# A change to a kernel

A Trainium2 kernel in Tile. Each change is traced through the code before it is run; then its result is given, and at the end why.

## The inputs

The reference program's inputs, by name, type and shape:

~~~text
x: float32 [4096, 512]
adj: int32 [4096, 4096]
L0_gnn_W: float32 [8, 512, 64]
L0_gnn_a: float32 [8, 128, 1]
L1_gnn_W1: float32 [8, 512, 64]
L1_gnn_a1: float32 [8, 128]
L1_gnn_Wo: float32 [512, 512]
L1_gnn_ao: float32 [1024]
L1_gnn_lin1_w: float32 [512, 1024]
L1_gnn_lin1_b: float32 [1024]
L1_gnn_lin2_w: float32 [1024, 512]
L1_gnn_lin2_b: float32 [512]
~~~

## The kernel

This version passes the check below. Parts that the changes do not touch are left out, as marked.

~~~python
import math
from contextlib import ExitStack
import concourse.bass as bass
import concourse.tile as tile
from concourse import mybir
from concourse.bass import ts
from concourse.masks import make_identity
from concourse._compat import with_exitstack
F32 = mybir.dt.float32
BF16 = mybir.dt.bfloat16
I32 = mybir.dt.int32
U8 = mybir.dt.uint8
# ... lines 13 to 16 left out
PSUM = bass.MemoryType.PSUM
DRAM = bass.MemoryType.DRAM
P = 128
N = 4096
F = 512
NT = N // P
NB = 512
NBLK = N // NB
NJ = NB // P
FC = F // P
G = 2
MG = 8
HID = 1024
HC = HID // P
HF = F // 2
ALPHA = 0.2
EPS = 1e-5
BIAS = -127.0
HS = 8
# ... lines 36 to 46 stand in the diff
def tail(lam, k):
    p = math.exp(-lam)
    for i in range(k):
        p *= lam / (i + 1)
    total = 0.0
    for i in range(k, k + 60):
        total += p
        p *= lam / (i + 1)
    return total
class Part:
    def __init__(self, t, lo, hi, last):
        self.t, self.lo, self.hi, self.last = t, lo, hi, last
        top = t * P
        r = 3 if t == 0 else 1
        self.segs = []
        j = lo
        while j < hi:
            lim = min(hi, (j // 1024 + 1) * 1024)
            lam, k = 0.0, j
            while k < lim:
                more = lam + rate(top, k)
                if k - j >= 8 * r and tail(more, 8 * r) > 3e-7:
                    break
                lam, k = more, k + 1
            if 0 < lim - k < 8:
                k = lim - 8
            self.segs.append((j, k - j, r))
            j = k
        lam = sum(rate(top, j) for j in range(lo, hi))
        k = 8
        while tail(lam, k) > 2e-6:
            k += 8
        self.k = k
        lams = [
            sum(rate(n, j) for n in range(top + h * HN, top + (h + 1) * HN) for j in range(lo, hi))
            for h in range(2)
        ]
        room = lambda lam: math.ceil((lam + 4.2 * math.sqrt(lam)) / P)
        self.n = room(sum(lams))
# ... lines 86 to 92 stand in the diff
        size = min(max(1, round(self.n / steps / 2)), GC // 2)
        for _ in range(steps - 1):
            assert a + size <= self.off and b - size >= self.chunks[0]
            out.append(([(a, size), (b - size, size)], list(range(size)), list(range(size, 2 * size))))
            a, b = a + size, b - size
        assert b - a <= GC
        out.append((
            [(a, b - a)],
            list(range(min(self.chunks[0], b) - a)),
            list(range(max(self.off, a) - a, b - a)),
        ))
        return out
# ... lines 105 to 111 stand in the diff
        self.aug = heads > 1
        self.width = dim + 1 if self.aug else dim
@with_exitstack
def dense_path(
    ctx: ExitStack,
    tc: tile.TileContext,
    x: bass.AP,
    adj: bass.AP,
    adj_t: bass.AP,
# ... lines 121 to 131 left out
):
# ... lines 133 to 135 left out
    st2 = Stage("l2", 1, 512, dest_first=True)
    const = ctx.enter_context(tc.tile_pool(name="const", bufs=1))
    dram = ctx.enter_context(tc.tile_pool(name="dram", bufs=1, space=DRAM))
    ident = const.tile([P, P], F32, name="ident")
    make_identity(nc, ident)
    ones = const.tile([P, P], F32, name="ones")
    nc.gpsimd.memset(ones, 1.0)
    eps = const.tile([P, 1], F32, name="eps")
    nc.gpsimd.memset(eps, EPS)
    mask_d = dram.tile([N, N], U8, name="mask_d")
    mask_t_d = dram.tile([NBLK, P, NT, NB], I8, name="mask_t_d")
    x1_d = dram.tile([N, F], F32, name="x1_d")
    for st in (st0, st1, st2):
        hs = st.heads
        st.h_d = dram.tile([N, hs * st.width], F32, name=f"h_{st.name}")
        st.d_row = dram.tile([hs * NT, P], F32, name=f"drow_{st.name}")
        st.u_row = dram.tile([hs * NT, P], F32, name=f"urow_{st.name}")
        st.v_row = dram.tile([hs * NT, P], F32, name=f"vrow_{st.name}")
        st.s = const.tile([P, hs, NT], F32, name=f"s_{st.name}")
        st.d = const.tile([P, hs, NT], F32, name=f"d_{st.name}")
        st.d2 = const.tile([P, hs, NT], F32, name=f"d2_{st.name}")
    def row_of(rows, h, lo, n):
        flat = rows.rearrange("a b -> (a b)")
        return flat[h * N + lo : h * N + lo + n].partition_broadcast(P)
    def load_projection(pool, st, w, a):
# ... lines 161 to 165 left out
        with tc.tile_pool(name=f"wload_{st.name}", bufs=2) as wp:
            for side in range(2):
                ab = wp.tile([P, hs, dm], F32, name="ab")
                nc.sync.dma_start(ab, a[:, ts(side, dm)].partition_broadcast(P))
                at = side if st.dest_first else 1 - side
                for c in range(FC):
                    prod = wp.tile([P, hs, dm], F32, name="prod")
                    nc.vector.tensor_mul(prod, w_sb[:, c], ab)
                    nc.vector.tensor_reduce(wa[:, c, at, :], prod, AX.X, OP.add)
# ... lines 175 to 183 left out
        ph = ps.tile([P, hs, dm], F32, name="ph")
# ... lines 185 to 196 left out
    def to_rows(sb, ps, cols, rows, hs):
        flat = cols.rearrange("p h t -> p (h t)")
        total = hs * NT
        for lo in range(0, total, P):
            n = min(P, total - lo)
            pr = ps.tile([P, P], F32, name="pr")
            nc.tensor.transpose(pr[:n, :], flat[:, lo : lo + n], ident)
            rsb = sb.tile([P, P], F32, name="rsb")
            nc.vector.tensor_copy(rsb[:n, :], pr[:n, :])
            nc.sync.dma_start(rows[lo : lo + n, :], rsb[:n, :])
    def row_shifts(st, first):
        hs = st.heads
        with tc.tile_pool(name=f"mx_{st.name}", bufs=1) as big, tc.tile_pool(
            name=f"mx2_{st.name}", bufs=2
        ) as sb, tc.tile_pool(name=f"mxp_{st.name}", bufs=2, space=PSUM) as ps:
# ... lines 212 to 214 left out
            for h in range(hs):
                t = big.tile([P, N], F32, name=f"db{h}")
                nc.sync.dma_start(t, row_of(st.d_row, h, 0, N))
# ... lines 218 to 220 left out
                db.append(t)
                dmin.append(lo)
            mx = big.tile([P, hs, NT], F32, name="mx")
            for t in range(NT):
                mk = sb.tile([P, N], U8, name="mk")
                if first:
                    raw = sb.tile([P, N], I32, name="raw")
# ... lines 228 to 232 left out
                for h in range(hs):
                    junk = big.tile([P, N], BF16, name="junk")
# ... lines 235 to 241 left out
            for h in range(hs):
                nc.vector.scalar_tensor_tensor(
                    z[:, h], mx[:, h], dmin[h], st.s[:, h], op0=OP.add, op1=OP.add
# ... lines 245 to 259 left out
    def column_sums(pool, ps, st, hsb):
# ... lines 261 to 263 left out
        for lo in range(0, w, step):
            pc = ps.tile([P, step], F32, name="pc")
            for c in range(NT):
                nc.tensor.matmul(
                    pc, ones, hsb[:, c, lo : lo + step], start=(c == 0), stop=(c == NT - 1)
# ... lines 269 to 271 left out
    def load_mask(pool, stage, b, first):
        tiles = []
        for g in range(NT // MG):
            mk = pool.tile([P, MG, NB], I8, name="mkt", bufs=6 if first else 5)
            if first:
# ... lines 277 to 292 left out
            tiles.append(mk)
        return tiles
    def weights(sb, st, masks, h, b):
# ... lines 296 to 299 left out
        for c in range(0, NT, G):
            lg = sb.tile([P, G, NB], F32, name="lg")
            for i in range(G):
                low = sb.tile([P, NB], F32, name="low")
                nc.scalar.activation(low, vb, AF.Identity, bias=st.d2[:, h, c + i : c + i + 1])
                nc.vector.scalar_tensor_tensor(
                    lg[:, i, :], ub, st.d[:, h, c + i : c + i + 1], low, op0=OP.add, op1=OP.max
                )
            mk = masks[c // MG][:, c % MG : c % MG + G, :]
            nc.vector.scalar_tensor_tensor(lg, lg, 0.0, mk, op0=OP.min, op1=OP.add)
            pw = sb.tile([P, G, NB], F32, name="pw")
            nc.scalar.activation(pw, lg, AF.Exp)
            yield c, pw
    def elu(sb, t):
        ex = sb.tile([P, F], F32, name="ex")
        nc.vector.tensor_scalar_min(ex, t, 0.0)
        nc.scalar.activation(ex, ex, AF.Exp)
        nc.vector.scalar_tensor_tensor(t, ex, -1.0, t, op0=OP.add, op1=OP.max)
    def layernorm(sb, tiles, dst):
        mv = sb.tile([P, NJ, 2], F32, name="mv")
        for j in range(NJ):
# ... lines 321 to 323 left out
        sd = sb.tile([P, NJ], F32, name="sd")
        nc.scalar.activation(sd, mv[:, :, 1], AF.Sqrt, bias=eps)
        nc.vector.reciprocal(sd, sd)
        for j in range(NJ):
# ... lines 328 to 330 left out
    def heads_attention(st, first, nxt, proj_of, finish):
        hs, dm, w = st.heads, st.dim, st.width
        with ExitStack() as pools:
            big = pools.enter_context(tc.tile_pool(name=f"big_{st.name}", bufs=1))
            proj = load_projection(big, nxt, *proj_of)
            sb = pools.enter_context(tc.tile_pool(name=f"sb_{st.name}", bufs=2))
            wk = pools.enter_context(tc.tile_pool(name=f"wk_{st.name}", bufs=3))
            pacc = pools.enter_context(tc.tile_pool(name=f"acc_{st.name}", bufs=2, space=PSUM))
            ps = pools.enter_context(tc.tile_pool(name=f"ps_{st.name}", bufs=1, space=PSUM))
            hsb = load_h(big, st)
            cs = column_sums(big, ps, st, hsb).rearrange("p (h w) -> p h w", h=hs)
            for b in range(NBLK):
                masks = load_mask(sb, sb, b, first)
                num = big.tile([P, NJ, hs, w], F32, name="num")
                for h in range(hs):
                    acc = pacc.tile([w, NB], F32, name="acc")
                    for c, pw in weights(wk, st, masks, h, b):
# ... lines 348 to 357 left out
                    po = pacc.tile([P, NJ, P], F32, name="po")
                    for j in range(NJ):
                        nc.tensor.transpose(po[:, j, :w], ot[:, ts(j, P)], ident[:w, :w])
                    nc.scalar.copy(num[:, :, h, :], po[:, :, :w])
                o = big.tile([P, NJ, F], F32, name="o")
                for j in range(NJ):
# ... lines 364 to 367 left out
                    nc.gpsimd.tensor_mul(fix, cs, none[:, :, None].to_broadcast([P, hs, w]))
# ... lines 369 to 371 left out
                    nc.gpsimd.tensor_mul(
                        o[:, j, :].rearrange("p (h o) -> p h o", h=hs),
                        nj[:, :, :dm],
                        rd[:, :, None].to_broadcast([P, hs, dm]),
                    )
                finish(sb, o, b)
                for j in range(NJ):
                    project(sb, ps, nxt, proj, o[:, j, :], b * NJ + j)
    def finish0(sb, o, b):
        for j in range(NJ):
            xr = sb.tile([P, F], F32, name="xr")
            nc.sync.dma_start(xr, x[ts(b * NJ + j, P), :])
            nc.gpsimd.tensor_add(o[:, j, :], o[:, j, :], xr)
        tiles = [o[:, j, :] for j in range(NJ)]
        layernorm(sb, tiles, tiles)
        for j in range(NJ):
            nc.sync.dma_start(x1_d[ts(b * NJ + j, P), :], tiles[j])
    def finish1(sb, o, b):
        for j in range(NJ):
            elu(sb, o[:, j, :])
    with tc.tile_pool(name="pre1", bufs=1) as big, tc.tile_pool(name="pre", bufs=3) as sb, \
            tc.tile_pool(name="prep", bufs=2, space=PSUM) as ps:
        proj = load_projection(big, st0, w0, a0)
        for t in range(NT):
            xr = sb.tile([P, F], F32, name="xr")
            nc.sync.dma_start(xr, x[ts(t, P), :])
            project(sb, ps, st0, proj, xr, t)
    row_shifts(st0, first=True)
    heads_attention(st0, True, st1, (w1, a1), finish0)
    row_shifts(st1, first=False)
    heads_attention(st1, False, st2, (wo, ao), finish1)
    st = st2
    row_shifts(st, first=False)
    with tc.tile_pool(name="big_l2", bufs=1) as big, tc.tile_pool(name="sb_l2", bufs=2) as sb, \
            tc.tile_pool(name="wk_l2", bufs=2) as wk, \
            tc.tile_pool(name="acc_l2", bufs=1, space=PSUM) as pacc, \
            tc.tile_pool(name="ps_l2", bufs=1, space=PSUM) as ps:
# ... lines 409 to 430 left out
        for b in range(NBLK):
# ... lines 432 to 451 left out
            nc.vector.scalar_tensor_tensor(rd, none, float(N), den, op0=OP.mult, op1=OP.add)
            nc.vector.reciprocal(rd, rd)
            ht = big.tile([P, FC, NB], F32, tag="ht", name="ht")
            for c in range(FC):
                g = ht[:, c, :]
                nc.vector.scalar_tensor_tensor(
                    g, none, cs[:, c : c + 1], acc[c], op0=OP.mult, op1=OP.add
# ... lines 459 to 469 left out
            y = big.tile([P, NJ, F], F32, tag="ht", name="y")
            for j in range(NJ):
                xr = sb.tile([P, F], F32, name="xr")
                nc.sync.dma_start(xr, x1_d[ts(b * NJ + j, P), :])
                nc.gpsimd.tensor_add(xr, xr, l2b)
                p2 = ps.tile([P, F], F32, name="pc")
# ... lines 476 to 480 left out
            tiles = [y[:, j, :] for j in range(NJ)]
            layernorm(sb, tiles, tiles)
            for j in range(NJ):
                nc.sync.dma_start(out[ts(b * NJ + j, P), :], tiles[j])
@with_exitstack
def sparse_path(
    ctx: ExitStack,
# ... lines 488 to 502 left out
):
    nc = tc.nc
    pts = parts()
    for n, p in enumerate(pts):
        p.first = sum(q.n for q in pts[:n])
        p.at = sum(q.blocks for q in pts[:n])
    total = sum(p.n for p in pts)
    blocks_ = sum(p.blocks for p in pts)
    most = max(p.blocks for p in pts)
# ... lines 512 to 514 left out
    const = ctx.enter_context(tc.tile_pool(name="sconst", bufs=1))
    dram = ctx.enter_context(tc.tile_pool(name="sdram", bufs=1, space=DRAM))
# ... lines 517 to 521 left out
    ones = const.tile([P, 1], F32, name="s_ones")
    nc.gpsimd.memset(ones, 1.0)
    share = const.tile([P, 1], F32, name="s_share")
    nc.gpsimd.memset(share, 1.0 / N)
# ... lines 526 to 538 left out
    class Stage2:
        def __init__(self, name, heads, dim, dest_first):
            self.name, self.heads, self.dim, self.dest_first = name, heads, dim, dest_first
            self.row = F + heads if heads > 1 else F + 2
            self.part = HF + heads // 2
            self.wide = HF + heads
            self.table = dram.tile([N + 1, self.row], F32, name=f"table_{name}")
            self.s = const.tile([P, NT, heads], F32, name=f"ss_{name}")
            self.s3 = const.tile([P, NT, 2, 3, heads], BF16, name=f"s3_{name}")
            self.xparts = const.tile([P, FC, NT], F32, name=f"xparts_{name}")
    st0 = Stage2("t0", 8, 64, dest_first=False)
    st1 = Stage2("t1", 8, 64, dest_first=True)
    st2 = Stage2("t2", 1, 512, dest_first=True)
    x1_d = dram.tile([N, F], F32, name="sx1_d")
    def load_projection(pool, st, w, a):
        hs, dm = st.heads, st.dim
        st.w = pool.tile([P, FC, 2, st.wide], F32, name=f"sw_{st.name}")
        for c in range(FC):
            for j in range(2):
                mine = st.w[:, c, j, :HF]
                if hs > 1:
                    nc.sync.dma_start(
                        mine.rearrange("p (k o) -> p k o", o=dm),
                        w[ts(j, hs // 2), ts(c, P), :].rearrange("k f o -> f k o"),
                    )
                else:
                    nc.sync.dma_start(mine, w[0, ts(c, P), ts(j, HF)])
        with tc.tile_pool(name=f"swload_{st.name}", bufs=2) as wp:
            for side in range(2):
                ab = wp.tile([P, hs, dm], F32, name="sab")
                nc.sync.dma_start(ab, a[:, ts(side, dm)].partition_broadcast(P))
                d = (side == 1) == st.dest_first
                for c in range(FC):
# ... lines 572 to 575 left out
                    if hs > 1:
                        at = HF if d else HF + hs // 2
                        nc.vector.tensor_reduce(
                            st.w[:, c, :, at : at + hs // 2],
                            prod.rearrange("p j (h d) -> p j h d", d=dm), AX.X, OP.add,
                        )
                    else:
                        nc.vector.tensor_reduce(st.w[:, c, int(d), HF:], prod, AX.XY, OP.add)
    def turn_in(sb, ps, st, src, t):
# ... lines 585 to 588 left out
        for c in range(FC):
            nc.scalar.activation(
                xt[:, c, :], pt[:, c, :], AF.Copy, accum_out=st.xparts[:, c, t : t + 1]
            )
        return xt
    def project_in(ps, st, columns, n=P):
        halves = []
        for j in range(2):
            ph = ps.tile([P, st.wide], F32, name="ph")
            for c in range(FC):
                nc.tensor.matmul(ph[:n], columns(c), st.w[:, c, j], start=(c == 0), stop=(c == FC - 1))
            halves.append(ph)
        return halves
    def project_out(sb, st, halves, t, n=P):
        hs = st.heads
        hrow = sb.tile([P, F + HS], F32, name="hrow")[:n, : st.row]
        if hs == 1:
            nc.scalar.copy(hrow[:, 0:1], ones[:n])
        for j, ph in enumerate(halves):
# ... lines 608 to 610 left out
        nc.sync.dma_start(st.table[t * P : t * P + n, :], hrow)
        st.hrow = hrow
# ... lines 613 to 617 left out
    def split_s(sb, st, lo, n):
        shape = [P, n, 2, st.heads]
        s2 = sb.tile([P, 8, 2, HS], F32, name="s2")[:, :n, :, : st.heads]
        nc.vector.tensor_tensor(
            s2,
            st.s[:, lo : lo + n, None, :].to_broadcast(shape),
            half[:, None, :, None].to_broadcast(shape),
            op=OP.mult,
        )
        part = st.s3[:, lo : lo + n]
        nc.vector.tensor_copy(part[:, :, :, 0, :], s2)
        nc.vector.tensor_sub(s2, s2, part[:, :, :, 0, :])
        nc.vector.tensor_copy(part[:, :, :, 1, :], s2)
        nc.vector.tensor_sub(part[:, :, :, 2, :], s2, part[:, :, :, 1, :])
    def project_mean(sb, ps, st):
        mean = sb.tile([P, FC], F32, name="mean")
        nc.vector.tensor_reduce(mean, st.xparts, AX.X, OP.add)
        nc.vector.tensor_scalar_mul(mean, mean, 1.0 / N)
        project_out(sb, st, project_in(ps, st, lambda c: mean[:, c : c + 1], 1), NT, 1)
    def mean_of_all_but(pool, ps, st, t):
        rest = pool.tile([P, 2, FC], F32, name="rest_mean")
        for i, (lo, hi) in enumerate(((0, t), (t + 1, NT))):
            if lo < hi:
                nc.vector.tensor_reduce(rest[:, i], st.xparts[:, :, lo:hi], AX.X, OP.add)
            else:
                nc.vector.memset(rest[:, i], 0.0)
        nc.vector.tensor_add(rest[:, 0], rest[:, 0], rest[:, 1])
        nc.vector.tensor_scalar_mul(rest[:, 0], rest[:, 0], 1.0 / N)
        halves = project_in(ps, st, lambda c: rest[:, 0, c : c + 1], 1)
        mrow = pool.tile([1, F + HS], F32, name="mrow")[:, : st.row]
        if st.heads == 1:
            nc.scalar.copy(mrow[:, 0:1], ones[:1])
        for j, ph in enumerate(halves):
            part = HF + st.heads // 2 if st.heads > 1 else HF + j
            at = j * st.part if st.heads > 1 else 1 + j * HF
            nc.scalar.copy(mrow[:, at : at + part], ph[:1, :part])
        return mrow
    def finish_mean(ps, st, mrow):
        lo = 0 if st.heads > 1 else 1
        mid = st.row // 2
        for a, b in ((lo, mid), (mid, st.row)):
            pm = ps.tile([P, st.wide], F32, name="ph")
            nc.tensor.matmul(pm[:1, : b - a], share, st.hrow[:, a:b], start=True, stop=True)
            nc.vector.tensor_add(mrow[:, a:b], mrow[:, a:b], pm[:1, : b - a])
        nc.sync.dma_start(st.table[N : N + 1, :], mrow)
    def edge_constants(big):
# ... lines 664 to 668 left out
        places = big.tile([P, N // KW, P], BF16, name="places")
# ... lines 670 to 672 left out
        for w in range(1, N // KW):
            nc.gpsimd.memset(places[64:65, w], w * KW / 8192)
        iota_e = big.tile([P, most * P], F32, name="iota_e")
        nc.gpsimd.iota(iota_e, [[1, most * P]], base=0, channel_multiplier=0, allow_small_or_imprecise_dtypes=True)
# ... lines 677 to 687 left out
        before = big.tile([P, P], F32, name="before")
# ... lines 689 to 693 left out
        after = big.tile([P, P], F32, name="after")
# ... lines 695 to 700 left out
        for i, value in enumerate((-8192.0, 2.0**-14 - 1.0)):
            tile_ = big.tile([P, 1], F32, name=f"value{i}")
            nc.gpsimd.memset(tile_, value)
            values.append(tile_)
        def by_parts(name, of, rows=slice(0, P), rest=None):
            out_ = big.tile([P, len(pts)], F32, name=name)
            if rest is not None:
                nc.gpsimd.memset(out_, rest)
            v = 0
            while v < len(pts):
                e = v
                while e < len(pts) and of(pts[e]) == of(pts[v]):
                    e += 1
                nc.gpsimd.memset(out_[rows, v:e], float(of(pts[v])))
                v = e
            return out_
        others = slice(HN, P)
        mids = by_parts("mids", lambda p: 0.5 - p.chunks[1] * P, others, 0.5)
        ends_at = by_parts("ends_at", lambda p: -p.n * P, others, 0.0)
        return frac, places, iota_e, iota_k, row1, own_b, before, values, mids, ends_at, by_parts
    def signs_of(sb, t, pieces=1):
        raw = sb.tile([P, N], I32, name="raw", bufs=2)
        sg = sb.tile([P, N], BF16, name="sg")
        w = N // pieces
# ... lines 725 to 728 left out
        return sg
    def find_edges(big, sb, ps, pk, constants, sg, beside):
        frac, places, iota_e, iota_k, row1, own_b, before, (less, under), mids, ends_at, by_parts = constants
        nv = len(pts)
        over = big.tile([P, 4, nv], F32, name="over")
        degs = big.tile([P, nv], F32, name="degs")
        counts = big.tile([P, nv], F32, name="counts")
        starts = big.tile([P, nv], F32, name="starts")
        ends = big.tile([P, nv], F32, name="ends")
# ... lines 738 to 744 stand in the diff
            at = 0
            for w0_ in range(p.lo // 1024 * 1024, p.hi, 1024):
                a, b = max(w0_, p.lo), min(w0_ + 1024, p.hi)
                key = pk.tile([P, 1024], F32, name="key")
                for j in [a] + list(range((a // KW + 1) * KW, b, KW)):
                    e, w = min(b, (j // KW + 1) * KW), j // KW
                    out_ = key[:, j - w0_ : e - w0_]
                    nc.tensor.matmul(out_, ident_b, sg[:, j:e], start=True, stop=False)
                    nc.tensor.matmul(out_, places[:, w], frac[:, j - w * KW : e - w * KW], start=False, stop=True)
                for j, n, r in p.segs:
                    if not a <= j < b:
                        continue
                    part = key[:, j - w0_ : j - w0_ + n]
# ... lines 758 to 767 left out
            skip = sum(n <= r8 for _, n, _ in p.segs)
            last = cand.rearrange("p (s e) -> p s e", e=r8)[:, skip:, r8 - 1]
            nc.vector.tensor_reduce(over[:, 0, v : v + 1], last, AX.X, OP.max)
# ... lines 771 to 778 left out
            nc.scalar.activation(qs[:, :k], lst, AF.Identity, bias=less, scale=8192.0)
# ... lines 780 to 783 left out
            nc.gpsimd.tensor_scalar(deg, balance, 0.5, k / 2, op0=OP.mult, op1=OP.add)
# ... lines 785 to 788 left out
            elif not p.last:
                nc.gpsimd.tensor_copy(degsum, deg)
            if p.last:
# ... lines 792 to 794 left out
                nc.gpsimd.tensor_scalar(mean[:, 2:3], sum_, 0.5, float(N), op0=OP.is_lt, op1=OP.mult)
# ... lines 796 to 801 left out
            prs = ps.tile([P, 1], F32, name="prs", tag="small")
            nc.tensor.matmul(prs, before, deg, start=True, stop=True)
            nc.scalar.activation(qs[:, k:], prs, AF.Identity, bias=ends_at[:, v : v + 1], scale=-1.0)
            lim = sb.tile([P, 1], F32, name="lim")
            nc.gpsimd.tensor_sub(lim, deg, mids[:, v : v + 1])
            first = starts[:, v : v + 1]
            nc.scalar.activation(first, prs, AF.Identity, bias=mids[:, v : v + 1], scale=-1.0)
            nc.scalar.activation(ends[:, v : v + 1], prs, AF.Identity, bias=lim)
            wide = p.blocks * P
            here = s1[:, p.at * P : p.at * P + wide]
            sides = sb.tile([P, 2, most * P], BF16, name="sides")[:, :, :wide]
            nc.scalar.activation(sides[:, 0], iota_e[:, :wide], AF.Sign, bias=first)
            nc.scalar.activation(sides[:, 1], iota_e[:, :wide], AF.Sign, bias=ends[:, v : v + 1], scale=-1.0)
# ... lines 815 to 818 left out
            shape = [P, 2, k + 1]
            for h in range(2):
                nc.scalar.activation(rhs[:, h, : k + 1], qs, AF.Copy, scale=half[:, h : h + 1])
            nc.gpsimd.tensor_mul(q2, qs[:, None, :].to_broadcast(shape), half[:, :, None].to_broadcast(shape))
# ... lines 823 to 825 left out
            for lo in range(0, nch, per):
                m = min(per, nch - lo)
                pl = ps.tile([P, m, k + 2], F32, name="pl")
                nc.tensor.matmul(
                    pl, ident_b, own_b[:, None, kmax - k :].to_broadcast([P, m, k + 2]), start=True, stop=False
                )
                last = None
                for block, groups, chunks in blocks_in(p, lo, m):
                    for of, w in ((rhs, k + 2), (rest, k + 1)):
                        if last:
                            nc.tensor.matmul(*last, start=False, stop=False)
                        last = pl[:, chunks, :w], s1[:, ts(p.at + block, P)], of[:, groups, :w]
                nc.tensor.matmul(*last, start=False, stop=True)
                cs = slice(c0 + lo, c0 + lo + m)
# ... lines 840 to 843 left out
                if k < 100:
                    shape = [P, m, k]
                    nc.vector.tensor_tensor(
                        sel, iota_k[:, lo : lo + m, :k], pl[:, :, k : k + 1].to_broadcast(shape), op=OP.is_equal
                    )
                    nc.vector.tensor_tensor(sel, sel, pl[:, :, :k], op=OP.mult)
                    nc.vector.tensor_reduce(src, sel, AX.X, OP.add)
# ... lines 851 to 859 left out
                nc.gpsimd.tensor_scalar(past, nl[:, cs], -0.5, 2.0 * N, op0=OP.is_lt, op1=OP.mult)
                nc.gpsimd.tensor_add(past, past, src)
                nc.gpsimd.tensor_copy(idx[:, cs], past)
            if p.last:
                beside(t)
        nc.vector.tensor_tensor(over[:, 1], degs, by_parts("room_k", lambda p: p.k - 0.5), op=OP.is_gt)
        groups = by_parts("room_n", lambda p: p.chunks[0] * P)
        nc.gpsimd.memset(groups[HN:], 2.0 * N * longest)
# ... lines 868 to 872 left out
        pt = ps.tile([P, nv], F32, name="pt_n", tag="small")
        nc.tensor.matmul(pt[:1], ones, counts, start=True, stop=True)
        full = big.tile([1, nv], F32, name="full")
        nc.vector.tensor_tensor(full, pt[:1], by_parts("room", lambda p: p.n * P)[:1], op=OP.is_gt)
        nc.gpsimd.memset(worst[:, 1:2], 0.0)
        nc.vector.tensor_reduce(worst[:1, 1:2], full, AX.X, OP.max)
        nc.vector.tensor_add(worst[:, 0:1], worst[:, 0:1], worst[:, 1:2])
        pf = ps.tile([P, 1], F32, name="prs", tag="small")
        nc.tensor.matmul(pf[:1], worst[:, 0:1], ones, start=True, stop=True)
        nc.vector.tensor_copy(flag, pf[:1])
    def blocks_in(p, lo, m):
# ... lines 884 to 898 stand in the diff
        def pick(self, a, base=0):
            at = 0
            for first, n in self.runs:
                yield slice(at, at + n), a[:, first - base : first - base + n]
                at += n
    def units_of(order):
# ... lines 905 to 916 stand in the diff
    class Attention:
        def __init__(self, st, gp, wk, pacc, ps):
# ... lines 919 to 932 stand in the diff
            st, hs = self.st, self.st.heads
            base, n = parts_of(t)[0].first, sum(p.n for p in parts_of(t))
            wide = n > WIDE
            for name, of in (("s", self.s), ("ls", self.ls)):
                of[t] = self.wk.tile(
                    [P, widest if wide else WIDE, hs], F32, name=f"{name}{hs}",
                    tag=f"{name}w" if wide else name, bufs=1 if wide else 3,
                )[:, :n]
            def scores(p, lo):
                pss = self.ps.tile([P, 20, 3, hs], F32, name="pss")
                m = min(20, p.n - lo)
                nc.tensor.matmul(
                    pss[:, :m], ident_b,
                    hole[:, p.first + lo : p.first + lo + m, :, None].to_broadcast([P, m, 3, hs]),
                    start=True, stop=False,
                )
                todo = blocks_in(p, lo, m)
                for block, groups, chunks in todo:
                    nc.tensor.matmul(
                        pss[:, chunks].rearrange("p m a h -> p m (a h)"),
                        s1[:, ts(p.at + block, P)],
                        st.s3[:, t, groups].rearrange("p g a h -> p g (a h)"),
                        start=False, stop=(block, groups, chunks) == todo[-1],
                    )
                return p.first - base + lo, pss[:, :m]
            def collect(lo, pss):
                nc.vector.tensor_reduce(
                    self.s[t][:, lo : lo + pss.shape[1]], pss.rearrange("p m a h -> p m h a"), AX.X, OP.add
# ... lines 961 to 964 left out
            last = scores(*cuts[-1])
            def rest():
                collect(*last)
                flat = self.s[t].rearrange("p m h -> p (m h)")
                nc.vector.scalar_tensor_tensor(
                    self.ls[t].rearrange("p m h -> p (m h)"), flat, ALPHA, flat, op0=OP.mult, op1=OP.max
                )
            return rest
        def weights(self, u):
            hs, base = self.st.heads, parts_of(u.t)[0].first
            z = self.wk.tile([P, GC, hs], F32, name="z")[:, : u.n]
# ... lines 976 to 978 left out
            else:
                d, by = u.g[:, : u.n, F + 1 : self.st.row], lambda a: a
# ... lines 981 to 986 left out
            if hs > 1:
                nc.scalar.activation(d, zd, AF.Exp)
                u.wp = self.ps.tile([P, GC, hs], F32, name="wp")
                nc.scalar.activation(u.wp[:, : u.n], z, AF.Exp)
            else:
                u.w = self.wk.tile([P, GC, hs], F32, name="w")
                nc.scalar.activation(u.w[:, : u.n], z, AF.Exp)
        def add(self, u):
            hs, n = self.st.heads, u.n
            if u.first:
                self.acc[u.t] = self.pacc.tile([P, 2, F], F32, name="acc")
                left = [sum(p.chunks[h] for p in pts if p.t == u.t) for h in range(2)]
                self.seen[u.t] = [0, 0], left
            sm = self.wk.tile([P, most_slots, HN], F32, name="sm")
            node = {k: nl[:, c : c + 1] for k, c in enumerate(u.chunks)}
            seen, left = self.seen[u.t]
            todo, at = [], 0
            for g, slots in enumerate(u.slots):
                of_g = iota_n[:, g * HN : (g + 1) * HN]
                if hs > 1:
                    k, n_ = slots[0], len(slots)
                    c = u.chunks[k]
                    assert u.chunks[k : k + n_] == list(range(c, c + n_))
                    shape = [P, n_, HN]
                    nc.vector.tensor_tensor(
                        sm[:, at : at + n_],
                        of_g[:, None, :].to_broadcast(shape),
                        nl[:, c : c + n_, None].to_broadcast(shape),
                        op=OP.is_equal,
                    )
                for i, k in enumerate(slots):
# ... lines 1018 to 1022 left out
                    todo.append((i, g, k, at + i, seen[g] == 1, seen[g] == left[g]))
                at += len(slots)
            todo.sort(key=lambda x: x[:2])
            acc, part = self.acc[u.t], self.st.part
            if hs > 1:
# ... lines 1028 to 1030 left out
                nc.vector.tensor_mul(body, body, wp[:, :, :, None].to_broadcast(body.shape))
                ways = [(acc[:, j, :part], lambda k, j=j: halves[:, 2 * k + j]) for j in range(2)]
            else:
                ways = [
                    (acc[:, 0, : HF + 1], lambda k: u.g[:, k, : HF + 1]),
                    (acc[:, 1, 1 : HF + 1], lambda k: u.g[:, k, HF + 1 : F + 1]),
                ]
            for m in sorted({x[0] for x in todo}):
                for out_, rows in ways:
                    for i, g, k, slot, start, stop in todo:
                        if i == m:
                            nc.tensor.matmul(
                                out_[g * HN : (g + 1) * HN], sm[:, slot], rows(k), start=start, stop=stop
# ... lines 1044 to 1054 left out
        def normal(self, sb, t):
            o = sb.tile([P, F], F32, name="o")
            acc, rd = self.acc.pop(t), self.den.pop(t)
            if self.st.heads > 1:
                shape = [P, 2, HS // 2, DM]
                nc.vector.tensor_tensor(
                    o.rearrange("p (j h w) -> p j h w", j=2, w=DM),
                    acc[:, :, :HF].rearrange("p j (h w) -> p j h w", w=DM),
                    rd.rearrange("p (j h) -> p j h", j=2)[:, :, :, None].to_broadcast(shape),
# ... lines 1064 to 1070 left out
    def elu(sb, o):
        ex = sb.tile([P, F], F32, name="ex")
        nc.scalar.activation(ex, o, AF.Relu, scale=-1.0)
        nc.scalar.activation(ex, ex, AF.Exp, scale=-1.0)
        return lambda: nc.vector.scalar_tensor_tensor(o, ex, -1.0, o, op0=OP.add, op1=OP.max)
    def layernorm(sb, y):
# ... lines 1077 to 1079 left out
        nc.vector.bn_aggr(mv, bs)
        rs = sb.tile([P, 2], F32, name="rstd")
        lg, r = rs[:, 0:1], rs[:, 1:2]
        nc.scalar.activation(lg, mv[:, 1:2], AF.Ln, bias=eps)
        nc.scalar.activation(r, lg, AF.Exp, scale=-0.5)
        def rest():
            nc.vector.scalar_tensor_tensor(lg, mv[:, 1:2], EPS, r, op0=OP.add, op1=OP.mult)
            nc.vector.scalar_tensor_tensor(lg, lg, -0.5, r, op0=OP.mult, op1=OP.mult)
            nc.vector.scalar_tensor_tensor(r, lg, 1.5, r, op0=OP.add, op1=OP.mult)
# ... lines 1089 to 1095 stand in the diff
                tc.tile_pool(name=f"hq_{st.name}", bufs=2, space=PSUM, reuse_waits="tile") as ps, \
                tc.manual_schedule():
# ... lines 1098 to 1108 stand in the diff
            at.weights(units[0])
            def divide(t):
                at.inverse(sb, t)
                o = at.normal(sb, t)
                return norm, t, o, finish(o, t, extra.pop(t))
            def norm(t, o, rest):
                rest()
                xt = turn_in(pp, ps, nxt, o, t)
                return project, t, xt
            def project(t, xt):
# ... lines 1119 to 1127 stand in the diff
                        ways.remove(way)
# ... lines 1129 to 1135 stand in the diff
                if u.first and pos + 2 < NT:
                    spread = at.spread(order[pos + 2])
                    extra[order[pos + 2]] = fetch(order[pos + 2])
# ... lines 1139 to 1161 stand in the diff
    with ExitStack() as pools:
        big = pools.enter_context(tc.tile_pool(name="eb", bufs=1))
        sb = pools.enter_context(tc.tile_pool(name="es", bufs=2))
        sg0 = signs_of(sb, 0, 8)
        constants = edge_constants(big)
        load_projection(big, st0, w0, a0)
        ps = pools.enter_context(tc.tile_pool(name="ep", bufs=1, space=PSUM))
        pp = pools.enter_context(tc.tile_pool(name="eq", bufs=2, space=PSUM))
        pk = pools.enter_context(tc.tile_pool(name="ek", bufs=2, space=PSUM))
        def beside(t):
            xr = sb.tile([P, F], F32, name="xr")
            nc.sync.dma_start(xr, x[ts(t, P), :])
            xt = turn_in(sb, pp, st0, xr, t)
            project_out(sb, st0, project_in(pp, st0, lambda c: xt[:, c, :]), t)
            if t % 8 == 7:
                split_s(sb, st0, t - 7, 8)
            if t == 8:
                load_projection(late, st1, w1, a1)
            if t == 16:
# ... lines 1181 to 1190 stand in the diff
        return xr
    def finish0(o, t, xr):
        nc.vector.tensor_add(o, o, xr)
        norm = layernorm(sb, o)
        def rest():
            norm()
            nc.sync.dma_start(x1_d[ts(t, P), :], o)
        return rest
# ... lines 1199 to 1221 stand in the diff
        nc.sync.dma_start(l2w, lin2_w.rearrange("(c p) o -> p c o", p=P))
        l1b_r = big.tile([HC, P], F32, name="sl1b_r")
        nc.sync.dma_start(l1b_r, lin1_b.rearrange("(c p) -> c p", p=P))
        l2b = big.tile([P, F], F32, name="sl2b")
        nc.sync.dma_start(l2b, lin2_b.partition_broadcast(P))
        hts, hids, ready, open_ = {}, {}, [], []
        def fold(t):
            o = at.normal(sb, t)
            elu(sb, o)()
            return o
        def turn(t, o):
            b = next(b for b, block in enumerate(blocks) if t in block)
            j, nb = blocks[b].index(t), len(blocks[b])
            if j == 0:
                while any(r[1] == b - 2 and r[0] is first_dense for r in ready):
# ... lines 1237 to 1246 left out
        def piece():
            close()
            of, *what = ready.pop(0)
            of(*what)
        def close():
            while open_:
                open_.pop(0)()
        def first_dense(b, ks):
            if 0 in ks:
                hids[b] = big.tile([P, HC, NB], F32, name="shid")
            for k in ks:
                n = len(blocks[b]) * P
# ... lines 1259 to 1264 left out
        def second_dense(b, j):
            t = blocks[b][j]
            xr = sb.tile([P, F], F32, name="xr", bufs=3)
            nc.sync.dma_start(xr, x1_d[ts(t, P), :])
            nc.vector.tensor_add(xr, xr, l2b)
            p2 = ps.tile([P, F], F32, name="p2", tag="p", bufs=2)
# ... lines 1271 to 1278 left out
            open_.append(rest)
        for t in order[:2]:
            at.spread(t)()
        at.weights(units[0])
# ... lines 1283 to 1286 left out
        pace = {t: 0.0 for t in blocks[0]}
        for last, block in zip(blocks, blocks[1:]):
            chunks = sum(u.n for u in units if u.t in block)
            pace.update((t, 2 * len(last) / chunks) for t in block)
        due, folded = 0.0, None
        for i, u in enumerate(units):
            pos = order.index(u.t)
            spread = at.spread(order[pos + 2]) if u.first and pos + 2 < NT else None
            if folded:
                turn(*folded)
                folded = None
            if i + 1 < len(units):
                at.weights(units[i + 1])
# ... lines 1300 to 1307 stand in the diff
            if spread:
                spread()
            due = min(due + u.n * pace[u.t], 2.5)
            while due >= 1 and ready:
                due -= 1
                piece()
        if folded:
            turn(*folded)
        at.inverse(sb, order[-1])
        turn(order[-1], fold(order[-1]))
        while ready:
# ... lines 1319 to 1321 left out
def gat_stack_kernel(
    ctx: ExitStack,
# ... lines 1324 to 1328 left out
):
    nc = tc.nc
    keep = ctx.enter_context(tc.tile_pool(name="keep", bufs=1))
    flag = keep.tile([1, 1], I32, name="flag")
    sparse_path(tc, flag, x, adj, *rest)
    full = nc.values_load(flag[0:1, 0:1], min_val=0, max_val=P, skip_runtime_bounds_check_because="a sum of 128 zeros and ones")
    with tc.If(full > 0):
        dense_path(tc, x, adj, adj_t, *rest)
def kernel(**inputs):
# ... lines 1338 to 1358 left out
    for name, a in host.items():
        a = np.ascontiguousarray(a)
        arrays[f"in_{name}_dram"] = a
        args.append(
            nc.dram_tensor(f"in_{name}_dram", a.shape, mybir.dt.from_np(a.dtype), kind="ExternalInput").ap()
        )
    args.append(nc.dram_tensor("out_0_dram", (N, F), F32, kind="ExternalOutput").ap())
# ... lines 1366 to 1369 left out
~~~

## The check

Each version is built for the chip and then run in the instruction-level simulator with its race detector on. The run must end, and the outputs must be finite and agree with the reference within bounds. A version can fail by a data race, a semaphore race, a deadlock, NaN or inf, wrong values, a read of memory that it has not written, or a refusal by the build. The simulator fills memory that was never written with NaN and refuses most reads of bytes that still belong to an earlier tile. Tile gives a tile its slot at its first write; tiles of one tag take their slots in the order in which the code first writes them, while other ready work may be reordered; a deadlock over slots is found when the kernel is built. The race detector takes semaphore waits and drains, with what follows from them, as order. Queue order serves between TensorE's matmuls and transposes, except in the row-tile case below; on another engine it does not order a compute instruction's write after an earlier compute instruction's read, whatever the distance. It also counts as data races, when nothing orders them, two engines on one PSUM bank and 32-partition quadrant, reads included; two matmuls from different row tiles of one tiling mode into one bank and quadrant; and two Pool instructions in which different Q7 cores both read or both write the same 16 partitions, the cores being counted from each operand's start partition. A wait on an engine's compute instruction covers its earlier compute instructions. Most reads of SBUF or PSUM bytes last written under another tensor's name are refused, padding included.

## Change 1, to the kernel above

~~~diff
--- before.py
+++ after.py
@@ -36,11 +36,15 @@
 DM = 64
 HN = P // 2
 GC = 6
-GB = 7
+GB = 6
+GL = 6
 KW = 512
 FAR = -1e30
+FIRST = [16, 17, 18, 19, 24, 25]
+LATE = 26 * P
+ORDER = FIRST + [20, 21, 22, 23] + list(range(15, -1, -1)) + list(range(26, NT))
 WIDE = 21
-GT = 4
+GT = 3
 RATE = 0.00195312 / (sum((i + 1) ** -0.5 for i in range(N)) / N) ** 2
 def rate(n, j):
     return min(1.0, RATE / math.sqrt((n + 1) * (j + 1)))
@@ -86,7 +90,7 @@
         self.chunks = [min(room(lam), self.n) for lam in lams]
         self.blocks = max(self.chunks)
         self.off = self.n - self.chunks[1]
-        assert self.off > 0 and self.chunks[0] + self.chunks[1] >= self.n
+        assert self.chunks[0] + self.chunks[1] >= self.n
     def units(self):
         a, b, out = 0, self.n, []
         steps = math.ceil(self.n / GC)
@@ -105,7 +109,9 @@
 def parts():
     cuts = [0, 256, 1024, 2304, N]
     out = [Part(0, a, b, b == N) for a, b in zip(cuts, cuts[1:])]
-    return out + [Part(t, 0, N, True) for t in range(1, NT)]
+    for t in range(1, NT):
+        out += [Part(t, 0, LATE, False), Part(t, LATE, N, True)] if t in FIRST else [Part(t, 0, N, True)]
+    return out
 class Stage:
     def __init__(self, name, heads, dim, dest_first):
         self.name, self.heads, self.dim, self.dest_first = name, heads, dim, dest_first
@@ -738,7 +744,7 @@
         degsum = big.tile([P, 1], F32, name="degsum")
         for v, p in enumerate(pts):
             t, k, c0, nch = p.t, p.k, p.first, p.n
-            if t > 0:
+            if t > 0 and p.lo == 0:
                 sg = signs_of(sb, t)
             size = sum(8 * r for _, _, r in p.segs)
             cand = sb.tile([P, size], F32, name="cand", bufs=1 if t == 0 else 2, tag="cand0" if t == 0 else "cand")
@@ -884,15 +890,16 @@
         out = []
         for i in range(p.blocks):
             mine = [(g, c - lo) for g, c in enumerate((i, p.off + i)) if i < p.chunks[g] and lo <= c < lo + m]
-            if len(mine) == 2:
+            if len(mine) == 2 and p.off:
                 out.append((i, slice(0, 2), slice(mine[0][1], mine[1][1] + 1, p.off)))
-            elif mine:
-                g, c = mine[0]
-                out.append((i, slice(g, g + 1), slice(c, c + 1)))
+            else:
+                out += [(i, slice(g, g + 1), slice(c, c + 1)) for g, c in mine]
         return out
     class Unit:
-        def __init__(self, t, runs, slots):
-            self.t, self.runs, self.slots = t, runs, slots
+        def __init__(self, p, runs, slots):
+            self.t, self.runs, self.slots = p.t, runs, slots
+            self.late = p.lo == LATE
+            self.rows = N + 1 if p.last else p.hi
             self.chunks = [c for first, n in runs for c in range(first, first + n)]
             self.n = len(self.chunks)
             self.first = self.last = False
@@ -905,12 +912,27 @@
         units = []
         for t in order:
             own = [
-                Unit(t, [(p.first + i, n) for i, n in runs], slots)
+                Unit(p, [(p.first + i, n) for i, n in runs], slots)
                 for p in pts if p.t == t for runs, *slots in p.units()
             ]
             own[0].first = own[-1].last = True
             units += own
         return units
+    class Gathering:
+        def __init__(self, units, buffers):
+            most = max(u.n for u in units if u.late)
+            ahead = [u for u in units if u.t in FIRST][: 2 * buffers]
+            ahead.sort(key=lambda u: u.late)
+            self.todo = ahead + [u for u in units if u not in ahead]
+            self.free = [buffers, GL]
+            assert most == 1
+        def go(self, gather, done=None):
+            if done:
+                self.free[done.late] += 1
+            while self.todo and self.free[self.todo[0].late]:
+                u = self.todo.pop(0)
+                self.free[u.late] -= 1
+                gather(u)
     def parts_of(t):
         return [p for p in pts if p.t == t]
     most_slots = max(len(u.slots[0]) + len(u.slots[1]) for u in units_of(range(NT)))
@@ -919,14 +941,14 @@
             self.st, self.gp, self.wk, self.pacc, self.ps = st, gp, wk, pacc, ps
             self.s, self.ls, self.acc, self.den, self.seen = {}, {}, {}, {}, {}
         def gather(self, u):
-            u.g = self.gp.tile([P, GC, F + HS], F32, name="g")
+            u.g = small.tile([P, 1, F + HS], F32, name="gl") if u.late else self.gp()
             for k, c in enumerate(u.chunks):
                 nc.gpsimd.indirect_dma_start(
                     out=u.g[:, k, : self.st.row],
                     out_offset=None,
-                    in_=self.st.table[:, :],
+                    in_=self.st.table[: u.rows, :],
                     in_offset=bass.IndirectOffsetOnAxis(ap=idx[:, c : c + 1], axis=0),
-                    bounds_check=N,
+                    bounds_check=u.rows - 1,
                     oob_is_err=False,
                 )
         def spread(self, t):
@@ -1089,7 +1111,7 @@
             nc.vector.tensor_scalar(y, y, mv[:, 0:1], r, op0=OP.subtract, op1=OP.mult)
         return rest
     def heads_layer(gp, wk, sb, pp, st, nxt, fetch, finish, clear):
-        order = list(range(NT - 1, -1, -1))
+        order = ORDER
         units = units_of(order)
         with tc.tile_pool(name=f"ha_{st.name}", bufs=2, space=PSUM, reuse_waits="tile") as pacc, \
                 tc.tile_pool(name=f"hp_{st.name}", bufs=1, space=PSUM, reuse_waits="tile") as one, \
@@ -1098,11 +1120,12 @@
             at = Attention(st, gp, wk, pacc, one)
             extra = {}
             if clear:
-                for _ in range(GB):
-                    g = gp.tile([P, GC * (F + HS)], F32, name="g")
-                    nc.scalar.activation(g, ones.to_broadcast(g.shape), AF.Copy, scale=0.0)
-            for u in units[:GB]:
-                at.gather(u)
+                for i in range(GB + GL):
+                    g = gp() if i < GB else small.tile([P, 1, F + HS], F32, name="gl")
+                    flat = g.rearrange("p k f -> p (k f)")
+                    nc.scalar.activation(flat, ones.to_broadcast(flat.shape), AF.Copy, scale=0.0)
+            gathers = Gathering(units, GB)
+            gathers.go(at.gather)
             for t in order[:2]:
                 at.spread(t)()
                 extra[t] = fetch(t)
@@ -1119,9 +1142,11 @@
                 return rows, t, project_in(ps, nxt, lambda c: xt[:, c, :])
             def rows(t, halves):
                 project_out(pp, nxt, halves, t)
-                return (split, t) if t % 8 == 0 else None
-            def split(t):
-                split_s(pp, nxt, t, 8)
+                out_.add(t)
+                lo = t // 8 * 8
+                return (split, lo) if out_.issuperset(range(lo, lo + 8)) else None
+            def split(lo):
+                split_s(pp, nxt, lo, 8)
             def run(of):
                 for way in list(ways):
                     if way[0] is of:
@@ -1129,7 +1154,7 @@
                         nxt_ = of(*way[1:])
                         if nxt_:
                             ways.append(nxt_)
-            ways = []
+            ways, out_ = [], set()
             for i, u in enumerate(units):
                 pos = order.index(u.t)
                 spread = None
@@ -1139,23 +1164,24 @@
                 run(project)
                 if i + 1 < len(units):
                     at.weights(units[i + 1])
-                if i == len(units) - 1:
-                    mrow = mean_of_all_but(pp, ps, nxt, u.t)
                 at.add(u)
-                if i + GB < len(units):
-                    at.gather(units[i + GB])
+                gathers.go(at.gather, u)
                 run(split)
                 run(rows)
                 run(norm)
                 if u.first and pos > 0:
+                    assert units[i - 1].last
                     ways.append((divide, order[pos - 1]))
                     run(divide)
                 if spread:
                     spread()
             ways.append((divide, order[-1]))
+            mrow = None
             while ways:
                 for of in (project, split, rows, norm, divide):
                     run(of)
+                    if mrow is None and len(out_) == NT - 1:
+                        mrow = mean_of_all_but(pp, ps, nxt, order[-1])
             finish_mean(ps, nxt, mrow)
     layers = ctx.enter_context(ExitStack())
     late = layers.enter_context(tc.tile_pool(name="late", bufs=1, side="right"))
@@ -1181,10 +1207,16 @@
                 load_projection(late, st2, wo, ao)
         find_edges(big, sb, ps, pk, constants, sg0, beside)
         project_mean(sb, pp, st0)
+    keep = ctx.enter_context(tc.tile_pool(name="lk", bufs=GT, reuse_waits="tile"))
+    small = ctx.enter_context(tc.tile_pool(name="ll", bufs=GL, reuse_waits="tile"))
     wk = ctx.enter_context(tc.tile_pool(name="lw", bufs=3, reuse_waits="tile"))
     sb = ctx.enter_context(tc.tile_pool(name="ls", bufs=2, reuse_waits="tile"))
     pp = layers.enter_context(tc.tile_pool(name="lp", bufs=2, side="right", reuse_waits="tile"))
-    gp = layers.enter_context(tc.tile_pool(name="lg", bufs=GB, side="right", reuse_waits="tile"))
+    more = layers.enter_context(tc.tile_pool(name="lg", bufs=GB - GT, side="right", reuse_waits="tile"))
+    turns = [0]
+    def gp():
+        turns[0] += 1
+        return (keep if (turns[0] - 1) % GB < GT else more).tile([P, GC, F + HS], F32, name="g")
     def fetch0(t):
         xr = sb.tile([P, F], F32, name="xr", bufs=3)
         nc.sync.dma_start(xr, x[ts(t, P), :])
@@ -1199,23 +1231,17 @@
     heads_layer(gp, wk, sb, pp, st0, st1, fetch0, finish0, True)
     heads_layer(gp, wk, sb, pp, st1, st2, lambda t: None, lambda o, t, _: elu(sb, o), False)
     layers.close()
-    with tc.tile_pool(name="tg", bufs=GT, side="right", reuse_waits="tile") as gp, \
-            tc.tile_pool(name="tb", bufs=1, side="right", reuse_waits="tile") as big, \
+    with tc.tile_pool(name="tb", bufs=1, side="right", reuse_waits="tile") as big, \
             tc.tile_pool(name="ta", bufs=2, space=PSUM, reuse_waits="tile") as pacc, \
             tc.tile_pool(name="tp", bufs=1, space=PSUM, reuse_waits="tile") as ps, tc.manual_schedule():
-        few = NT - 12
-        blocks = [[NT - 1, NT - 2], [NT - 3 - i for i in range(NJ)]]
-        blocks += [[1 + b, few // 2 - b, few // 2 + 1 + b, few - b] for b in range(few // NJ)]
-        blocks.insert(3, [NT - 9, 0, NT - 8, NT - 7])
-        blocks.append([NT - 10, NT - 11])
+        blocks = [FIRST[:2], FIRST[2:], [20, 21, 22, 23], [31, 0, 30, 29]]
+        blocks += [[1, 14, 15, 26], [2, 13, 8, 10], [3, 12, 5, 9], [4, 11, 6, 7], [27, 28]]
         assert sorted(sum(blocks, [])) == list(range(NT))
         order = [t for block in blocks for t in block]
         units = units_of(order)
-        at = Attention(st2, gp, wk, pacc, ps)
-        for _ in range(GT):
-            nc.gpsimd.memset(gp.tile([P, GC, F + HS], F32, name="g"), 0.0)
-        for u in units[:GT]:
-            at.gather(u)
+        at = Attention(st2, lambda: keep.tile([P, GC, F + HS], F32, name="g"), wk, pacc, ps)
+        gathers = Gathering(units, GT)
+        gathers.go(at.gather)
         l1w = big.tile([P, FC, HID], F32, name="sl1w")
         nc.sync.dma_start(l1w, lin1_w.rearrange("(c p) o -> p c o", p=P))
         l2w = big.tile([P, HC, F], F32, name="sl2w")
@@ -1300,8 +1326,7 @@
             if u.first and pos > 0:
                 at.inverse(sb, order[pos - 1])
             at.add(u)
-            if i + GT < len(units):
-                at.gather(units[i + GT])
+            gathers.go(at.gather, u)
             close()
             if u.first and pos > 0:
                 folded = order[pos - 1], fold(order[pos - 1])
~~~

### Trace

1. Diff in order.
 - Constants: `GB` 7 to 6, new `GL = 6`, `FIRST`, `LATE = 3328`, `ORDER`, `GT` 4 to 3.
 - `Part`: drops `self.off > 0`. `parts()`: row tiles in `FIRST` get two parts, columns [0,3328) and [3328,4096).
 - `find_edges`: `sg` loaded only where `p.lo == 0`.
 - `blocks_in`: one entry per half when `p.off` is 0.
 - `Unit`: takes the part, adds `late` and `rows`. `Gathering`: new issue order with two slot counters.
 - `gather`: late units use tag `gl` in `small`, others `gp()`; the table is sliced to `u.rows`.
 - `heads_layer`: new order, `GB + GL` slots cleared, `split` by a set, `mean_of_all_but` moved to the tail loop.
 - Pools: `keep` (3), `small` (6), `more` (3). Last layer: `tg` and its memsets go, `keep` is reused, new `blocks`.

2. Sizes of the split parts. `RATE` is 0.00195312/(126.55/4096)^2 = 2.046. For t=16, rows contribute 2.785 and the early columns 113.93, so lam = 649 and n = ceil((649+107)/128) = 6. For late columns the factor is 12.62: lam = 72, n = ceil((72+36)/128) = 1, each half 1, `off` = 0. For t=17, 18, 19 the early n is 6; for t=24 (533+97) and t=25 (522+96) it is 5; late is 1 each time. Every early part is at most `GC`, so one unit, and `assert most == 1` holds.

3. Does `off = 0` break slicing? `units()` gives `[(0, 1)]` with slots `[0]` and `[0]`. In `blocks_in`, both halves map to chunk 0; the old slice would have had step 0, but `len(mine) == 2 and p.off` sends it to the `else`, giving two entries on one block. In `find_edges` both matmuls add into the same `pl` chunk, separated by the half masks in `rhs`, inside one start/stop group. In `scores` the two tuples differ in `groups`, so `todo[-1]` is unique. In `add`, halves 0 and 1 get separate `sm` slots 0 and 1, and `left` sums `p.chunks[h]` over both parts, so `stop` lands on the late unit.

4. Column windows for the late part: `w0_` = 3072, a = 3328, b = 4096; j = 3328 ends at 3584, then 3584 to 4096; `key` columns 256..1024. The segment has lam 0.57 at most and tail(0.57, 8) is about 1.7e-7, below 3e-7: one segment of 768, `cand` of 8, k = 8. `skip` is 0, so the `over` reduction is not empty. `sg` is loaded at the early part and survives for the late one, as the two are consecutive in `pts`. The degree sum lines 785 to 794 are partly left out; `elif not p.last` copies `degsum` for the early part, and how `sum_` is chosen is not printed.

5. Do hole rows stay out of bounds for early units? `past` adds 2N = 8192, above 3327. Valid sources are below 3328. Index N (mean) arises only under `if p.last`, where `rows = N + 1`. For t=0, parts end at 256, 1024, 2304, and each slice matches its columns. Closed.

6. Table ordering: an early gather reads `table[:3328]`, rows of tiles 0..25. `ORDER` writes tiles 26..31 last, outside that range, and the mean row is N. Late gathers read the whole table, so they depend on all row writes and on `finish_mean`. The tracked slice covers every row an index can reach.

7. Slot rotation in the heads layers. Clearing takes turns 0..5: keep 0,1,2, more 0,1,2. Then `ahead` holds 12 units, sorted to six early and six late; `free` goes from [6, 6] to [0, 0]. At i=0, `done` e16 frees one and the next unit (t=20) takes the next turn, the buffer e16 held. Early units finish in the order gathered, so six consecutive turns always cover three slots in each pool. l16 frees a `gl`, but no later late unit exists in that layer. Middle and last trips keep this FIFO.

8. The last layer, with 3 slots: e16, e17, e18, l16, l17, l18 go first. After e16: e19, l19, then blocked. After e17: e24, l24. After e18: e25, l25. `at.weights(units[i + 1])` at i=1 needs e17, at i=5 needs e19: both already gathered. No unit is read without `u.g`. The blocks contain 0..31 once each.

9. Holes without memset: who wrote those bytes? All of `keep` and `small` were cleared in the first layer by `nc.scalar.activation(flat, ..., scale=0.0)`, then gathered into by two layers. `keep` and `small` are entered on `ctx`, so `layers.close()` does not release them. The later holes therefore hold finite old rows. A hole's `nl` is below -0.5 and matches no entry of `iota_n`, so its row of `sm` is zero and finite stale values contribute nothing. `more` closes with `layers`, and nothing in the last layer reads it. The ACT operand is a broadcast SBUF column with a matching 2-D shape; the Trainium skill's ScalarE page gives `func(scale * in + bias)`, so ones scaled by 0 under Copy give zeros.

10. Space: before, 7 x 12480 = 87360 bytes; now 37440 + 37440 + 12480 = 87360. Last layer: 4 x 12480 = 49920 against 37440 + 12480 = 49920. Equal. Split tiles add four blocks overall, about 1 KiB in `s1` at two bytes a column, plus six-column growth of small tiles. The total cannot be formed here.

11. Tail loop: is the mean taken at the right moment? Tiles 26..31 have one unit each. When the main loop ends, tile 28 has been output, 29 awaits project, 30 awaits norm. Round 1 outputs 29 (30 in the set). Round 2 outputs 30: the set has 31 = `NT - 1`, and `mean_of_all_but` runs directly after `rows`, before norm(31). It reads `xparts[:, :, 0:31]`, all written, and takes the memset branch for (32, 32). Both `ph` halves were consumed by rows(30), so the two PSUM slots free in order. Round 3 writes `hrow` for 31, which `finish_mean` then uses. `mrow` is not None.

12. `split`: group 16..23 completes at 23, 8..15 at 8, 0..7 at 0, 24..31 at 31; each triggers once, because only the final member makes the superset true. Each later call covers `st.s[:, lo:lo+8]` after all eight are written.

13. Semaphores, PSUM pairs and row tiles: no manual semaphore is added. The two half matmuls of a late unit use different 64-partition output halves, as the earlier units do, with queue order on TensorE. The removed Pool memsets leave no dependent reader uncovered (step 9).

14. Weighing: the riskiest new access is the last layer's read of never-gathered hole rows in `keep` and `small`; the clear of all `GB + GL` slots keeps their bytes finite. The early gather overlapping late row writes is closed by `self.rows` with `bounds_check=u.rows - 1`. What remains open is the unprinted `sum_` choice and the exact space total. The printed lines show no fault, so a pass is forecast.

Verdict before the run: it passes the check (chance of passing: 77 in 100).

### Result

The version passed the check. It also gave the right result on a Trainium2 chip.

## Why change 1 passed

A near version deadlocked:

~~~text
DeadlockException: Deadlock detected!
Tile ph_10094 (needed by I-10095, InstMatmult from kernel.py::605) is waiting for a slot of tag 'ph' (without tag= or offset=, a tile's tag is its name) of pool 'hq_t0' (bufs=2); all of that tag's slots are held by ph_10079, ph_10084.
Tile g_10367 (needed by I-10370, InstDMACopy from kernel.py::946) is waiting for a slot of tag 'g' (without tag= or offset=, a tile's tag is its name) of pool 'lk' (bufs=3); all of that tag's slots are held by g_10275, g_10351, g_9725.
If the tiles on a line above must be live at the same time, raise bufs= for their tag or give some of them another tag.
  line 1390, in kernel: with tile.TileContext(nc) as tc:
~~~

From that version to this one:

~~~diff
--- before.py
+++ after.py
@@ -1165,6 +1165,4 @@
                 if i + 1 < len(units):
                     at.weights(units[i + 1])
-                if i == len(units) - 1:
-                    mrow = mean_of_all_but(pp, ps, nxt, u.t)
                 at.add(u)
                 gathers.go(at.gather, u)
@@ -1179,7 +1177,10 @@
                     spread()
             ways.append((divide, order[-1]))
+            mrow = None
             while ways:
                 for of in (project, split, rows, norm, divide):
                     run(of)
+                    if mrow is None and len(out_) == NT - 1:
+                        mrow = mean_of_all_but(pp, ps, nxt, order[-1])
             finish_mean(ps, nxt, mrow)
     layers = ctx.enter_context(ExitStack())
~~~

It could most easily have broken where `mean_of_all_but` allocates its own two `ph` tiles in a tag with `bufs=2`. The rule comes from the message and the code: a third `ph` needs a slot, and slots free only when `project_out`, run by `rows`, has read the earlier halves.

The near version called it inside the loop when `i == len(units) - 1`. There `run(project)` has just filled both slots for tile 28, and `run(rows)` comes later in the code. The message shows this: `ph_10094` waits while `ph_10079` and `ph_10084` hold the tag. Likely the readers of those halves queue behind the mean's own work; the copy lines are left out. The `g_10367` line is likely a consequence, since `at.add` comes after the stuck call.

The original kernel had the same call but ended on tile 0. Its four parts give at least four units, so tile 1 was projected and copied out before the last one. `ORDER` now ends on single-unit tiles 26 to 31.

The passing version waits for `len(out_) == NT - 1`, first tested true right after `rows` of tile 30, when no `ph` is pending. It also puts `xparts` columns 29 and 30 before the read; the early call would have preceded both (not run).

The trace in hindsight. The forecast was right. Step 11 decided it: after the main loop tile 28 is out, tile 29 awaits `project`, tile 30 awaits `norm`; round 1 makes 30 tiles in the set, round 2 makes 31, and the mean follows `rows` of tile 30 with both `ph` halves consumed. Recounts of the part sizes, four added blocks, 87360 and 49920 bytes, and the last layer's slot trips agree.

Step 14 named the hole rows as the riskiest access, while the near run broke at the mean. Step 4 left `sum_` open and step 10 the space total; the pass settles both for this build and these inputs. Step 5's mean index rested partly on left-out lines.

To carry over. When a change reorders a software pipeline so that the last items have fewer steps, recheck each call placed at "the last iteration": list which tiles of its tag are still unread there, and whether their readers come later in the code.
